# A change to a kernel

A Trainium2 kernel in Tile for eight cores. Each change is traced through the code before it is run; then its result is given, and at the end why.

## The inputs

From the reference program:

~~~python
kernel_name = 'mk_seq_postln_d1_jaxref_r8_444841'
~~~

The reference program's inputs, by name, type and shape, before any split over the cores:

~~~text
L0_attn_x: bfloat16 [4, 1024, 128]
L0_attn_log_A_diag: bfloat16 [128, 16]
L0_attn_B_w: bfloat16 [16, 128]
L0_attn_C_w: bfloat16 [128, 16]
L0_attn_D_vec: bfloat16 [128]
L0_ffn_ln1_w: bfloat16 [128]
L0_ffn_ln1_b: bfloat16 [128]
L0_ffn_ln2_w: bfloat16 [128]
L0_ffn_ln2_b: bfloat16 [128]
L0_ffn_conv_w: bfloat16 [128, 1, 3]
L0_ffn_attn_w: bfloat16 [128, 384]
L0_ffn_proj_w: bfloat16 [128, 128]
L0_ffn_router_w: bfloat16 [128, 4]
L0_ffn_expert_wv: bfloat16 [4, 128, 1024]
L0_ffn_expert_proj: bfloat16 [4, 512, 128]
~~~

## The kernel

This version passes the check below. Parts that the changes do not touch are left out, as marked.

~~~python
import numpy as np
import concourse.bass as bass
import concourse.tile as tile
from concourse import mybir
F32 = mybir.dt.float32
BF = mybir.dt.bfloat16
ALU = mybir.AluOpType
ACTF = mybir.ActivationFunctionType
AX = mybir.AxisListType
EPS = 1e-5
S8 = float(1.0 / np.sqrt(8.0))
def input_shard_spec():
    return {"L0_attn_x": (("core_a", "core_b"), None, None)}
def _tables():
    p = np.arange(128)
    ident = np.eye(128, dtype=np.float32)
    l = np.arange(8)
    j = p // 16
    negpow = np.where(l[None] >= j[:, None], -(l[None] - j[:, None]), -1e30).astype(np.float32)
    wscale = -(7 - j)[:, None].astype(np.float32)
# ... lines 21 to 38 stand in the diff
    cst_np, dyn_np = _tables()
    V, A, G, T, S = nc.vector, nc.scalar, nc.gpsimd, nc.tensor, nc.sync
    x_in = ins["L0_attn_x"]
    out = outs[0]
    pid = nc.partition_id()
    par = pid % 2
    with (
        tc.tile_pool(name="cst", bufs=1) as cp,
        tc.tile_pool(name="work", bufs=2) as wp,
        tc.tile_pool(name="pt", bufs=6) as ppool,
        tc.tile_pool(name="big", bufs=2, space=bass.MemoryType.PSUM) as bigp,
        tc.tile_pool(name="acc", bufs=1, space=bass.MemoryType.PSUM) as accp,
        tc.tile_pool(name="mid", bufs=3, space=bass.MemoryType.PSUM) as midp,
    ):
        def sb(name, shape, dt=F32):
            return cp.tile(shape, dt, name=name)
        def big(name):
# ... lines 56 to 251 stand in the diff
        wkv = sb("wkv", [128, 384], BF)
        wq = sb("wq", [128, 256], BF)
        wq4 = wqkv[:].rearrange("d (k h t f) -> d k h t f", k=3, h=16, t=2)
        G.tensor_copy(out=wkv[:, 0:128], in_=wqkv[:, 128:256])
        G.tensor_copy(out=wkv[:, 256:384], in_=wqkv[:, 256:384])
        G.tensor_copy(out=wq[:, 0:128], in_=wqkv[:, 0:128])
        for k, dst in ((0, wq[:, 128:256]), (1, wkv[:, 128:256])):
            dv = dst.rearrange("d (h t f) -> d h t f", h=16, t=2)
            G.tensor_scalar(out=dv[:, :, 0, :], in0=wq4[:, k, :, 1, :], scalar1=-1.0, scalar2=None, op0=ALU.mult)
# ... lines 261 to 281 stand in the diff
                yield
            free[0] -= k
        def prep(a):
            s0, s1 = a * 256, a * 256 + 256
            fast = a == 0
            nm = "_%d" % a
            def wt(name, shape, dt=F32):
                return wp.tile(shape, dt, name=name + nm, tag=name)
            if fast:
                A.activation(hc[:, s0:s1], hT[:, s0:s1], ACTF.Copy, scale=convf[:, 0:1])
            else:
                G.tensor_scalar(out=hc[:, s0:s1], in0=hT[:, s0:s1], scalar1=convf[:, 0:1], scalar2=None, op0=ALU.mult)
                yield
            for t in (1, 2):
                V.scalar_tensor_tensor(out=hc[:, s0:s1], in0=hT[:, s0 + t:s1 + t], scalar=convf[:, t:t + 1], in1=hc[:, s0:s1], op0=ALU.mult, op1=ALU.add)
            V.tensor_copy(out=hcb[:, 0, s0:s1], in_=hc[:, s0:s1])
            (V if fast else G).tensor_sub(out=hcb[:, 1, s0:s1], in0=hc[:, s0:s1], in1=hcb[:, 0, s0:s1])
            if not fast:
                yield
            V.tensor_copy(out=hcq[:, a], in_=hcb[:, :, s0:s1].rearrange("d e (r p) -> d e r p", p=2)[:, :, :, bass.ds(par, 1)])
            yield from need(2)
            KQ = [mid("KQ%d_%d" % (a, t)) for t in range(2)]
            for t in range(2):
                for e in range(2):
                    T.matmul(KQ[t][:, 0:384], hcb[:, e, s0 + t * 128:s0 + t * 128 + 128], wkv[:], start=(e == 0), stop=(e == 1))
                for e in range(2):
                    T.matmul(KQ[t][:, 384:512], hcq[:, a, e], wq[:, t * 128:t * 128 + 128], start=(e == 0), stop=(e == 1), skip_group_check=True)
            yield
            XK = XKs[a % 2]
            t1 = wt("t1", [128, 2, 16, 8])
            t2 = wt("t2", [128, 2, 16, 8])
            kf = wt("kf", [128, 3, 16, 8])
            u1 = wt("u1", [128, 16, 8])
            u2 = wt("u2", [128, 16, 8])
            hd = lambda ap: ap.rearrange("p (h d) -> p h d", d=8)
            bc = lambda ap: ap.unsqueeze(1).to_broadcast([128, 16, 8])
            vv = [hd(KQ[b][:, 256:384]) for b in range(2)]
            for b in range(2):
                V.tensor_tensor(out=t1[:, b], in0=hd(KQ[b][:, 0:128]), in1=bc(ck4[:, 2 * a + b]), op=ALU.mult)
                V.tensor_tensor(out=t2[:, b], in0=hd(KQ[b][:, 128:256]), in1=bc(sk4[:, 2 * a + b]), op=ALU.mult)
                V.tensor_tensor(out=(u1, u2)[b][:], in0=hd(KQ[b][:, 384:512]), in1=bc((cq4, sq4)[b][:, a]), op=ALU.mult)
                A.copy(out=Vst[:, 2 * a + b, :, 0:8], in_=vv[b])
            E = V if fast else G
            E.tensor_add(out=kf[:, 0:2], in0=t1[:], in1=t2[:])
            E.tensor_add(out=kf[:, 2], in0=u1[:], in1=u2[:])
            for b in range(2):
                V.tensor_sub(out=Vst[:, 2 * a + b, :, 8:16], in0=vv[b], in1=Vst[:, 2 * a + b, :, 0:8])
            free[0] += 2
            yield
# ... lines 331 to 337 stand in the diff
                G.tensor_mul(out=sq[:, 2], in0=kf[:, 2], in1=kf[:, 2])
            A.copy(out=XK2[:, :, 0:24].rearrange("p x (s d) -> p x s d", d=8)[:, :, 0:3:2], in_=kf2.unsqueeze(2).to_broadcast([128, 32, 2, 8]))
# ... lines 340 to 358 stand in the diff
            yield
            if not fast:
                yield
            yield from need(1)
            kt = mid("kt%d" % a, BF)
            for m in range(4):
                for b in range(2):
                    T.transpose(kt[:, m * 256 + b * 128:m * 256 + b * 128 + 128], XK[:, b, 4 * m:4 * m + 4, :].rearrange("p h r -> p (h r)"), identb[:])
            yield
            V.tensor_copy(out=Kst[:, :, s0:s1], in_=kt[:].rearrange("p (m k) -> p m k", m=4))
            free[0] += 1
            yield from need(1)
            qt = mid("qt%d" % a, BF)
            for m in range(4):
                T.transpose(qt[:, m * 128:m * 128 + 128], XK[:, 2, 4 * m:4 * m + 4, :].rearrange("p h r -> p (h r)"), identb[:])
# ... lines 374 to 389 stand in the diff
            rs = wp.tile([128, 1], F32, name="rs" + nm, tag="rs")
            V.bn_stats(out=s6[:], in_=src)
# ... lines 392 to 403 stand in the diff
            a, P, banks = st["a"], st["P"], st["banks"]
            fresh = a not in accs
            if fresh:
                accs[a] = accp.tile([128, 512], F32, name="O%d" % a, tag="O")
                left[a] = 16 * (2 * a + 2)
            O = accs[a]
            for b in range(2):
                for h, kind, col in banks[b]:
                    for (i, c) in ([(2 * a + 1, col), (2 * a, col + 128)] if kind == "d" else [(kind, col)]):
                        left[a] -= 1
                        T.matmul(O[:, h * 17:h * 17 + 17], P[:, b, c:c + 128], Vst[:, i, h, :],
                                 start=fresh, stop=left[a] == 0, skip_group_check=True)
                        fresh = False
            if left[a] == 0:
                got[a] = norm(a, O)
        def qk(st):
            a, banks = st["a"], st["banks"]
            sp = st["sp"] = big("s%d_%s" % (a, "_".join(str(t) for t in banks[0])))
            for z, (_, kind, _) in enumerate(banks[0]):
                for (off, i, qlo) in ([(64, 2 * a + 1, 64), (128, 2 * a, 0)] if kind == "d" else [(0, kind, 0)]):
                    for b in range(2):
                        h, _, col = banks[b][z]
                        m, g = h // 4, h % 4
                        c0 = b * 512 + col + off
                        T.matmul(sp[:, c0:c0 + 128 - qlo], Kst[32 * g:32 * g + 32, m, i * 128:(i + 1) * 128],
                                 Qst[32 * g:32 * g + 32, m, a * 128 + qlo:a * 128 + 128], start=True, stop=True)
        fold = lambda ap: ap.rearrange("p b (h c) -> p (b h) c", h=2)
        def expo(st):
            a, banks = st["a"], st["banks"]
            sp3 = st["sp"][:].rearrange("p (b k) -> p b k", b=2)
            kinds = [t[1] for t in banks[0]]
            nd = st["nd"] = kinds.count("d")
            n = sum(256 if k == "d" else 128 for k in kinds)
            if nd == 0:
                P = ppool.tile([128, 2, 512], BF, name="P%d_%s" % (a, "_".join(str(t) for t in banks[0])), tag="P")
                A.activation(P[:, :, 0:n], sp3[:, :, 0:n], ACTF.Exp, scale=S8)
            else:
                r = nd % 2
                P = PD[3 * r + nrot[r] % 3]
                nrot[r] += 1
                if nd == 2:
                    A.activation(fold(P[:])[:, :, 64:256], fold(sp3)[:, :, 64:256], ACTF.Exp, scale=S8)
                else:
                    A.activation(P[:, :, 64:n], sp3[:, :, 64:n], ACTF.Exp, scale=S8)
            st["P"] = P
        def msk(st):
            P = st["P"]
            if st["nd"] == 2:
                ap = fold(P[:])[:, :, 64:192]
                V.tensor_tensor(out=ap, in0=ap, in1=maskb[:].unsqueeze(1).to_broadcast([128, 4, 128]), op=ALU.min)
            elif st["nd"] == 1:
                ap = P[:, :, 64:192]
                V.tensor_tensor(out=ap, in0=ap, in1=maskb[:].unsqueeze(1).to_broadcast([128, 2, 128]), op=ALU.min)
        pipe = []
        def phase(new):
            pipe.append(new)
            for fn, st in zip((qk, expo, msk, pv), pipe[::-1]):
                if st is not None:
                    fn(st)
            del pipe[:-3]
        def steps(a):
            out = []
            for mm in range(0, 4, 2):
                for gp in range(2):
                    hs = [[4 * mm + 2 * gp + b, 4 * mm + 4 + 2 * gp + b] for b in range(2)]
                    both = [[(hs[b][0], "d", 0), (hs[b][1], "d", 256)] for b in range(2)]
                    if a == 0:
                        out.append(both)
                    elif a == 1:
                        for e in range(2):
                            out.append([[(hs[b][e], "d", 0), (hs[b][e], 0, 256), (hs[b][e], 1, 384)] for b in range(2)])
                    elif a == 2:
                        for e in range(2):
                            out.append([[(hs[b][e], i, 128 * i) for i in range(4)] for b in range(2)])
                        out.append(both)
                    else:
                        for e in range(2):
                            out.append([[(hs[b][e], i, 128 * i) for i in range(4)] for b in range(2)])
                            out.append([[(hs[b][e], "d", 0), (hs[b][e], 4, 256), (hs[b][e], 5, 384)] for b in range(2)])
            return out
# ... lines 484 to 486 left out
        def norm(a, O):
            O3 = O[:, 0:272].rearrange("p (h e) -> p h e", e=17)
            rl = wp.tile([128, 16], F32, name="rl%d" % a, tag="rl")
            V.reciprocal(out=rl[:], in_=O3[:, :, 16])
            ys = wp.tile([128, 16, 8], F32, name="ys%d" % a, tag="ys")
            V.tensor_reduce(out=ys[:], in_=O3[:, :, 0:16].rearrange("p h (t d) -> p h d t", t=2), axis=AX.X, op=ALU.add)
            V.tensor_tensor(out=ys[:], in0=ys[:], in1=rl[:].unsqueeze(2).to_broadcast([128, 16, 8]), op=ALU.mult)
            if dbg: dbg("ys%d" % a, ys[:].rearrange("p h d -> p (h d)"))
            return ys
        def tail(a):
            while a not in got:
                yield
# ... lines 499 to 501 left out
            def wt(name, shape, dt=F32):
                return wp.tile(shape, dt, name="%s_%d" % (name, a), tag=name)
            yield from need(1)
            t0 = mid("t0_%d" % a)
            T.transpose(t0[:, 0:128], ys[:].rearrange("p h d -> p (h d)"), ident)
            yield
            yT = wt("yT", [128, 128])
            V.tensor_copy(out=yT[:], in_=t0[:, 0:128])
            yield
            T.matmul(t0[:, 128:256], yT[:], projf[:], start=True, stop=True)
            yield
            x2 = wt("x2", [128, 128])
            V.tensor_add(out=x2[:], in0=t0[:, 128:256], in1=x1q[:, a])
            free[0] += 1
            if dbg: dbg("x2_%d" % a, x2[:])
            mu, rs = layer_stats(x2[:], "a%d" % a)
            yield
            xs = wt("xs", [128, 128])
            yield
            h2 = wt("h2", [128, 128])
            V.tensor_scalar(out=h2[:], in0=x2[:], scalar1=mu, scalar2=rs, op0=ALU.subtract, op1=ALU.mult)
            E.tensor_mul(out=h2[:], in0=h2[:], in1=ln2f[:, 0:128])
            E.tensor_add(out=h2[:], in0=h2[:], in1=ln2f[:, 128:256])
            h2b = wt("h2b", [128, 128], BF)
            G.tensor_copy(out=h2b[:], in_=h2[:])
            G.tensor_add(out=xs[:], in0=x2[:], in1=x1q[:, a])
            yield
            yield from need(1)
            t1 = mid("t1_%d" % a)
            T.transpose(t1[:, 0:128], h2[:], ident)
            yield
            hTt = wt("hTt", [128, 128])
            V.tensor_copy(out=hTt[:], in_=t1[:, 0:128])
            yield
            T.matmul(t1[:, 128:132], hTt[:], rtf[:], start=True, stop=True)
            yield
            mx = wt("mx", [128, 1])
            V.tensor_reduce(out=mx[:], in_=t1[:, 128:132], axis=AX.X, op=ALU.max)
            mk = wt("mk", [128, 4])
            V.tensor_scalar(out=mk[:], in0=t1[:, 128:132], scalar1=mx[:], scalar2=None, op0=ALU.is_ge)
            free[0] += 1
            hb4 = wt("hb4", [128, 4, 128], BF)
            for e in range(4):
                V.tensor_scalar(out=hb4[:, e], in0=h2b[:], scalar1=mk[:, e:e + 1], scalar2=None, op0=ALU.mult)
            yield
            yield from need(1)
            hm_ps = mid("hm%d" % a, BF)
            for e in range(4):
                T.transpose(hm_ps[:, e * 128:(e + 1) * 128], hb4[:, e], identb[:])
            yield
            hm = wt("hms", [128, 4, 128], BF)
            V.tensor_copy(out=hm[:].rearrange("p e t -> p (e t)"), in_=hm_ps[:, 0:512])
            free[0] += 1
            yield
            yield from need(2)
            gv = [mid("g%d" % a), mid("v%d" % a)]
            for part in range(2):
                for ft in range(4):
                    f0 = part * 512 + ft * 128
                    for e in range(4):
                        T.matmul(gv[part][:, ft * 128:(ft + 1) * 128], wv[:, e, f0:f0 + 128], hm[:, e], start=(e == 0), stop=(e == 3))
                    if ft % 2 == 1:
                        yield
                if part == 0:
                    th = wt("th", [128, 512])
                    A.activation(th[:], gv[0][:], ACTF.Tanh, scale=0.5)
            V.scalar_tensor_tensor(out=th[:], in0=th[:], scalar=1.0, in1=gv[0][:], op0=ALU.add, op1=ALU.mult)
            ac = wt("ac", [128, 4, 128], BF)
            V.scalar_tensor_tensor(out=ac[:].rearrange("p f t -> p (f t)"), in0=th[:], scalar=0.5, in1=gv[1][:], op0=ALU.mult, op1=ALU.mult)
            free[0] += 2
            yield
            yield
            yield from need(1)
            po = mid("po%d" % a)
            for ft in range(4):
                T.matmul(po[:], ac[:, ft], ep[:, ft].rearrange("p e c -> p (e c)"), start=(ft == 0), stop=(ft == 3))
            yield
            for e in range(4):
                V.scalar_tensor_tensor(out=xs[:], in0=po[:, e * 128:(e + 1) * 128], scalar=mk[:, e:e + 1], in1=xs[:], op0=ALU.mult, op1=ALU.add)
            free[0] += 1
            mu, rs = layer_stats(xs[:], "b%d" % a)
            yield
            yield
            V.tensor_scalar(out=ob[:, a], in0=xs[:], scalar1=mu, scalar2=rs, op0=ALU.subtract, op1=ALU.mult)
        def advance(gens, times=1):
            for _ in range(times):
# ... lines 588 to 601 stand in the diff
                for g in list(gens):
                    if g in gone or next(g, "end") == "end":
                        gone.add(g)
                        gens.remove(g)
            for a in range(4):
                while a and pr[a] not in gone:
                    work([pr[a]])
                bg = list(plan[a])
                for banks in steps(a):
                    phase({"a": a, "banks": banks})
                    work(bg)
            for _ in range(3):
                phase(None)
                work(bg)
# ... lines 616 to 621 stand in the diff
            cc.remote_dma_broadcast_einops(ev[:], ob[:].rearrange("p a d -> p (a d)"), remote_sem=recv, repeat="R p f -> S p R f")
            cc.wait_inc(recv, 16, acquire=[ev[:]])
        ov = out[:, :, :].rearrange("b (a q p) d -> q b p a d", a=4, p=2)
        evv = ev[:].rearrange("q (b p) (a d) -> q b p a d", p=2, a=4)
        for b in range(4):
            for p in range(2):
                (S if p else A).dma_start(out=ov[:, b, p], in_=evv[:, b, p])
def kernel(tc, ins, outs):
    body(tc, ins, outs)
~~~

## The check

Each version is built for the chip and then run in the instruction-level simulator with its race detector on. The run must end, and the outputs must be finite and agree with the reference within bounds. A version can fail by a data race, a semaphore race, a deadlock, NaN or inf, wrong values, a read of memory that it has not written, or a refusal by the build. The simulator fills memory that was never written with NaN and refuses most reads of bytes that still belong to an earlier tile. Tile gives a tile its slot at its first write; tiles of one tag take their slots in the order in which the code first writes them, while other ready work may be reordered; a deadlock over slots is found when the kernel is built.

## Change 1, to the kernel above

~~~diff
--- before.py
+++ after.py
@@ -21,18 +21,18 @@
     d16 = (p[:, None] % 16 == np.arange(16)[None]).astype(np.float32)
     negl = -np.broadcast_to(l[None] + 1.0, (128, 8)).astype(np.float32)
     d8 = (p[:, None] // 16 == np.arange(8)[None]).astype(np.float32)
+    cst = np.concatenate([negpow, wscale, d16, negl, d8], 1).astype(np.float32)
     inv = 1.0 / 10000.0 ** (np.arange(0, 8, 2, dtype=np.float64) / 8)
     inv = np.concatenate([inv, inv])
     def rope(t):
         fr = t[..., None] * inv
         return [np.cos(fr).reshape(128, -1), np.sin(fr).reshape(128, -1)]
     ck = rope(p[:, None] + 128 * np.arange(8)[None])
-    cst = np.concatenate([ident, negpow, wscale, d16, negl, d8] + ck, 1).astype(np.float32)
     u = np.arange(64)
     dyn = []
     for par in (0, 1):
         msk = np.where(p[:, None] <= 2 * u[None] + par, 3e38, 0.0)
-        dyn.append(np.concatenate([msk] + rope(256 * np.arange(4)[None] + 2 * p[:, None] + par), 1))
+        dyn.append(np.concatenate([msk] + rope(256 * np.arange(4)[None] + 2 * p[:, None] + par) + ck, 1))
     return cst, np.stack(dyn).reshape(256, -1).astype(np.float32)
 def body(tc, ins, outs, dbg=None):
     nc = tc.nc
@@ -56,196 +56,152 @@
             return bigp.tile([128, 1024], F32, name=name, tag="big")
         def mid(name, dt=F32):
             return midp.tile([128, 512 if dt == F32 else 1024], dt, name=name, tag="mid")
+        sched = tc.manual_schedule()
+        sched.__enter__()
+        dma = lambda q, dst, src: q.dma_start(out=dst, in_=src)
         xt = sb("xt", [128, 1024], BF)
-        S.dma_start(out=xt[:], in_=x_in[0].rearrange("(c l) d -> c (l d)", l=8))
-        rows = sb("rows", [64, 128], BF)
-        V.memset(rows[:], 0.0)
         lA = sb("lA", [128, 16], BF)
         Cw = sb("Cw", [128, 16], BF)
-        A.dma_start(out=lA[:], in_=ins["L0_attn_log_A_diag"][:, :])
-        A.dma_start(out=Cw[:], in_=ins["L0_attn_C_w"][:, :])
-        S.dma_start(out=rows[0:16, :], in_=ins["L0_attn_log_A_diag"][:, :].flatten().rearrange("(g r) -> g r", g=16))
-        S.dma_start(out=rows[16:32, :], in_=ins["L0_attn_C_w"][:, :].flatten().rearrange("(g r) -> g r", g=16))
-        S.dma_start(out=rows[32:48, :], in_=ins["L0_attn_B_w"][:, :])
-        S.dma_start(out=rows[48:49, :], in_=ins["L0_attn_D_vec"][:].unsqueeze(0))
-        S.dma_start(out=rows[49:50, :], in_=ins["L0_ffn_ln1_w"][:].unsqueeze(0))
-        S.dma_start(out=rows[50:51, :], in_=ins["L0_ffn_ln1_b"][:].unsqueeze(0))
+        rows = sb("rows", [48, 128], BF)
+        rows2 = sb("rows2", [3, 128], BF)
         cst = sb("cst", [128, cst_np.shape[1]])
-        A.dma_start(out=cst[:], in_=nc.inline_tensor(cst_np, name="cst_t")[:, :])
         convw = sb("convw", [128, 3], BF)
-        A.dma_start(out=convw[:], in_=ins["L0_ffn_conv_w"][:, 0, :])
         wqkv = sb("wqkv", [128, 384], BF)
-        S.dma_start(out=wqkv[:], in_=ins["L0_ffn_attn_w"][:, :])
-        dyn = sb("dyn", [128, 128])
+        dyn = sb("dyn", [128, dyn_np.shape[1]])
+        projw = sb("projw", [128, 128], BF)
+        rtw = sb("rtw", [128, 4], BF)
+        ln2wb = sb("ln2wb", [128, 256], BF)
+        wv = sb("wv", [128, 4, 1024], BF)
+        ep = sb("ep", [128, 4, 4, 128], BF)
         dyn_d = nc.inline_tensor(dyn_np, name="dyn_t")
-        S.dma_start(out=dyn[:], in_=dyn_d[bass.ds(par * 128, 128), :])
-        projw = sb("projw", [128, 128], BF)
-        S.dma_start(out=projw[:], in_=ins["L0_ffn_proj_w"][:, :])
-        rtw = sb("rtw", [128, 4], BF)
-        S.dma_start(out=rtw[:], in_=ins["L0_ffn_router_w"][:, :])
-        ln2wb = sb("ln2wb", [128, 256], BF)
-        S.dma_start(out=ln2wb[:, 0:128], in_=ins["L0_ffn_ln2_w"][:].partition_broadcast(128))
-        S.dma_start(out=ln2wb[:, 128:256], in_=ins["L0_ffn_ln2_b"][:].partition_broadcast(128))
-        wv = sb("wv", [128, 4, 1024], BF)
-        S.dma_start(out=wv[:], in_=ins["L0_ffn_expert_wv"][:, :, :].rearrange("e c f -> c e f"))
-        ep = sb("ep", [128, 4, 4, 128], BF)
+        fold16 = lambda t: t.flatten().rearrange("(g r) -> g r", g=16)
+        dma(S, xt[:], x_in[0].rearrange("(c l) d -> c (l d)", l=8))
+        dma(A, lA[:], ins["L0_attn_log_A_diag"][:, :])
+        dma(S, rows[0:16, :], ins["L0_attn_B_w"][:, :])
+        dma(A, cst[:], nc.inline_tensor(cst_np, name="cst_t")[:, :])
+        dma(S, rows[16:32, :], fold16(ins["L0_attn_log_A_diag"][:, :]))
+        dma(S, rows[32:48, :], fold16(ins["L0_attn_C_w"][:, :]))
+        dma(A, Cw[:], ins["L0_attn_C_w"][:, :])
+        dma(S, rows2[0:1, :], ins["L0_attn_D_vec"][:].unsqueeze(0))
+        dma(S, rows2[1:2, :], ins["L0_ffn_ln1_w"][:].unsqueeze(0))
+        dma(S, rows2[2:3, :], ins["L0_ffn_ln1_b"][:].unsqueeze(0))
+        dma(S, convw[:], ins["L0_ffn_conv_w"][:, 0, :])
+        dma(S, wqkv[:], ins["L0_ffn_attn_w"][:, :])
+        dma(S, dyn[:], dyn_d[bass.ds(par * 128, 128), :])
+        dma(S, projw[:], ins["L0_ffn_proj_w"][:, :])
+        dma(S, rtw[:], ins["L0_ffn_router_w"][:, :])
+        dma(S, ln2wb[:, 0:128], ins["L0_ffn_ln2_w"][:].partition_broadcast(128))
+        dma(S, ln2wb[:, 128:256], ins["L0_ffn_ln2_b"][:].partition_broadcast(128))
+        dma(S, wv[:], ins["L0_ffn_expert_wv"][:, :, :].rearrange("e c f -> c e f"))
         for e in range(4):
-            S.dma_start(out=ep[:, :, e, :], in_=ins["L0_ffn_expert_proj"][e].rearrange("(t f) c -> f t c", t=4))
+            dma(S, ep[:, :, e, :], ins["L0_ffn_expert_proj"][e].rearrange("(t f) c -> f t c", t=4))
         o = [0]
         def take(n):
             r = cst[:, o[0]:o[0] + n]
             o[0] += n
             return r
-        ident, negpow, wscale, d16, negl, d8, cosk, sink = take(128), take(8), take(1), take(16), take(8), take(8), take(64), take(64)
+        negpow, wscale, d16, negl, d8 = take(8), take(1), take(16), take(8), take(8)
+        ident_t = sb("ident", [128, 128])
+        ident = ident_t[:]
+        G.memset(ident, 0.0)
+        G.affine_select(out=ident, in_=ident, compare_op=ALU.not_equal, fill=1.0, base=0, pattern=[[-1, 128]], channel_multiplier=1)
         identb = sb("identb", [128, 128], BF)
+        warm = sb("warm", [128, 512], BF)
+        V.memset(warm[:], 0.0)
+        Zb = sb("Zb", [128, 240], BF)
+        V.memset(Zb[:], 0.0)
+        Bz = sb("Bz", [128, 129])
+        V.memset(Bz[:, 0:1], 0.0)
+        dec = sb("dec", [128, 16, 128])
+        V.memset(dec[:, :, 0:1], 0.0)
+        hT = sb("hT", [128, 1026])
+        V.memset(hT[:, 0:2], 0.0)
+        Vst = sb("Vst", [128, 8, 16, 17], BF)
+        V.memset(Vst[:, :, :, 16:17], 1.0)
         V.tensor_copy(out=identb[:], in_=ident)
-        d16b = sb("d16b", [128, 16], BF)
-        V.tensor_copy(out=d16b[:], in_=d16)
-        maskb = sb("maskb", [128, 128], BF)
-        G.tensor_copy(out=maskb[:].rearrange("p (t u) -> p t u", t=2), in_=dyn[:, 0:64].unsqueeze(1).to_broadcast([128, 2, 64]))
         epsc = sb("epsc", [128, 2])
         G.memset(epsc[:, 0:1], -0.5)
-        pt_ps = mid("pt_ps", BF)
-        T.transpose(pt_ps[:, 0:64], rows[:], identb[0:64, 0:64])
-        P32 = sb("P32", [128, 64])
-        V.tensor_copy(out=P32[:], in_=pt_ps[:, 0:64])
-        Zb = sb("Zb", [128, 240], BF)
-        G.memset(Zb[:], 0.0)
-        V.tensor_copy(out=Zb[:, 112:128], in_=pt_ps[:, 32:48])
-        convf = sb("convf", [128, 3])
-        G.tensor_copy(out=convf[:], in_=convw[:])
-        lw1, lb1 = P32[:, 49:50], P32[:, 50:51]
+        heat = [accp.tile([128, 512], F32, name="heat", tag="O")]
+        def warmup(n):
+            for _ in range(n):
+                T.matmul(heat[0][:], warm[:, 0:128], warm[:], start=True, stop=True)
+        warmup(8)
         rep = sb("rep", [128, 2, 8, 16], BF)
         V.tensor_copy(out=rep[:, 0], in_=lA[:].unsqueeze(1).to_broadcast([128, 8, 16]))
-        G.tensor_copy(out=rep[:, 1], in_=Cw[:].unsqueeze(1).to_broadcast([128, 8, 16]))
         ec_ps = mid("ec_ps", BF)
         T.transpose(ec_ps[:, 0:128], rep[:, 0].rearrange("p a b -> p (a b)"), identb[:])
-        T.transpose(ec_ps[:, 128:256], rep[:, 1].rearrange("p a b -> p (a b)"), identb[:])
+        xT_ps = mid("xT_ps", BF)
+        for l in range(8):
+            T.transpose(xT_ps[:, l * 128:(l + 1) * 128], xt[:, l * 128:(l + 1) * 128], identb[:])
+        pt_ps = mid("pt_ps", BF)
+        T.transpose(pt_ps[:, 0:48], rows[:], identb[0:48, 0:48])
         ET = sb("ET", [128, 128])
         A.activation(ET[:], ec_ps[:, 0:128], ACTF.Exp)
-        CT = sb("CT", [128, 128])
-        V.tensor_copy(out=CT[:], in_=ec_ps[:, 128:256])
+        Gf = sb("Gf", [128, 128])
+        A.activation(Gf[:], ET[:], ACTF.Exp, scale=wscale)
+        W = sb("W", [128, 128, 16])
+        def make_w(q):
+            V.tensor_tensor(out=W[:, 32 * q:32 * q + 32], in0=Gf[:, 32 * q:32 * q + 32].unsqueeze(2).to_broadcast([128, 32, 16]),
+                            in1=d16.unsqueeze(1).to_broadcast([128, 32, 16]), op=ALU.mult)
+        XT = sb("XT", [128, 8, 128], BF)
+        V.tensor_copy(out=XT[:].rearrange("p a b -> p (a b)"), in_=xT_ps[:])
+        V.tensor_copy(out=Zb[:, 112:128], in_=pt_ps[:, 0:16])
+        make_w(0)
+        P32 = sb("P32", [128, 32])
+        A.copy(out=P32[:], in_=pt_ps[:, 16:48])
         E2 = sb("E2", [128, 16])
         A.activation(E2[:], P32[:, 0:16], ACTF.Exp)
         C2 = P32[:, 16:32]
-        Gf = sb("Gf", [128, 128])
-        A.activation(Gf[:], ET[:], ACTF.Exp, scale=wscale)
-        Ghl = sb("Ghl", [128, 2, 128], BF)
-        V.tensor_copy(out=Ghl[:, 0], in_=Gf[:])
-        V.tensor_sub(out=Ghl[:, 1], in0=Gf[:], in1=Ghl[:, 0])
-        W = sb("W", [128, 2, 128, 16], BF)
-        for h, eng in ((0, V), (1, V)):
-            eng.tensor_tensor(out=W[:, h], in0=Ghl[:, h].unsqueeze(2).to_broadcast([128, 128, 16]),
-                              in1=d16b[:].unsqueeze(1).to_broadcast([128, 128, 16]), op=ALU.mult)
         A8 = sb("A8", [128, 16])
         A.activation(A8[:], E2[:], ACTF.Exp, scale=-8.0)
-        dec = sb("dec", [128, 16, 128])
-        G.tensor_copy(out=dec[:], in_=A8[:].unsqueeze(2).to_broadcast([128, 16, 128]))
-        G.memset(dec[:, :, 0:1], 0.0)
+        bt_ps = mid("bt_ps")
+        for j in range(8):
+            T.matmul(bt_ps[:, 0:128], Zb[:, 112 - 16 * j:240 - 16 * j], XT[:, j], start=(j == 0), stop=(j == 7))
+        def make_dec(q):
+            A.copy(out=dec[:, 4 * q:4 * q + 4, 1:128], in_=A8[:, 4 * q:4 * q + 4].unsqueeze(2).to_broadcast([128, 4, 127]))
+        A.copy(out=Bz[:, 1:129], in_=bt_ps[:, 0:128])
+        make_dec(0)
+        Bt, Bs = Bz[:, 1:129], Bz[:, 0:128]
+        make_w(1)
+        make_w(2)
+        make_w(3)
+        V.tensor_copy(out=rep[:, 1], in_=Cw[:].unsqueeze(1).to_broadcast([128, 8, 16]))
+        T.transpose(ec_ps[:, 128:256], rep[:, 1].rearrange("p a b -> p (a b)"), identb[:])
+        T.transpose(pt_ps[:, 64:67], rows2[:], identb[0:3, 0:3])
+        P3 = sb("P3", [128, 3])
+        A.copy(out=P3[:], in_=pt_ps[:, 64:67])
+        lw1, lb1 = P3[:, 1:2], P3[:, 2:3]
+        CT = sb("CT", [128, 128])
+        A.copy(out=CT[:], in_=ec_ps[:, 128:256])
         a2 = sb("a2", [128, 16, 8])
         G.tensor_tensor(out=a2[:], in0=E2[:].unsqueeze(2).to_broadcast([128, 16, 8]),
                         in1=negl.unsqueeze(1).to_broadcast([128, 16, 8]), op=ALU.mult)
-        A.activation(a2[:], a2[:], ACTF.Exp)
-        G.tensor_tensor(out=a2[:], in0=a2[:], in1=C2.unsqueeze(2).to_broadcast([128, 16, 8]), op=ALU.mult)
-        CA = sb("CA", [128, 16, 8, 8])
-        G.tensor_tensor(out=CA[:].rearrange("p g l d -> p (g l) d"),
-                        in0=a2[:].rearrange("p g l -> p (g l)").unsqueeze(2).to_broadcast([128, 128, 8]),
-                        in1=d8.unsqueeze(1).to_broadcast([128, 128, 8]), op=ALU.mult)
-        M = sb("M", [128, 16, 8, 8])
-        ETv = ET[:].rearrange("p (g d) -> p g d", d=8).unsqueeze(2).to_broadcast([128, 16, 8, 8])
-        CTv = CT[:].rearrange("p (g d) -> p g d", d=8).unsqueeze(2).to_broadcast([128, 16, 8, 8])
-        npv = negpow.unsqueeze(1).unsqueeze(3).to_broadcast([128, 16, 8, 8])
-        V.tensor_tensor(out=M[:], in0=ETv, in1=npv, op=ALU.mult)
-        A.activation(M[:], M[:], ACTF.Exp)
-        V.tensor_tensor(out=M[:], in0=M[:], in1=CTv, op=ALU.mult)
+        D1 = sb("D1", [128, 1])
+        G.tensor_scalar(out=D1[:], in0=P3[:, 0:1], scalar1=1.0, scalar2=None, op0=ALU.add)
         dgf = sb("dgf", [128, 128])
-        D1 = sb("D1", [128, 1])
-        G.tensor_scalar(out=D1[:], in0=P32[:, 48:49], scalar1=1.0, scalar2=None, op0=ALU.add)
         G.tensor_scalar(out=dgf[:], in0=ident, scalar1=D1[:], scalar2=None, op0=ALU.mult)
         dg = sb("dg", [128, 2, 128], BF)
         G.tensor_copy(out=dg[:, 0], in_=dgf[:])
         G.tensor_sub(out=dg[:, 1], in0=dgf[:], in1=dg[:, 0])
-        xT_ps = mid("xT_ps", BF)
-        for l in range(8):
-            T.transpose(xT_ps[:, l * 128:(l + 1) * 128], xt[:, l * 128:(l + 1) * 128], identb[:])
-        XT = sb("XT", [128, 8, 128], BF)
-        A.copy(out=XT[:, 0:4].rearrange("p a b -> p (a b)"), in_=xT_ps[:, 0:512])
-        V.tensor_copy(out=XT[:, 4:8].rearrange("p a b -> p (a b)"), in_=xT_ps[:, 512:1024])
-        bt_ps = mid("bt_ps")
-        for j in range(8):
-            T.matmul(bt_ps[:, 0:128], Zb[:, 112 - 16 * j:240 - 16 * j], XT[:, j], start=(j == 0), stop=(j == 7))
-        Bt = sb("Bt", [128, 128])
-        A.copy(out=Bt[:], in_=bt_ps[:, 0:128])
-        Bs = sb("Bs", [128, 2, 129], BF)
-        G.memset(Bs[:, :, 0:1], 0.0)
-        V.tensor_copy(out=Bs[:, 0, 1:129], in_=bt_ps[:, 0:128])
-        V.tensor_sub(out=Bs[:, 1, 1:129], in0=bt_ps[:, 0:128], in1=Bs[:, 0, 1:129])
-        H = sb("H", [128, 16, 128])
-        for half in range(2):
-            U = big("U%d" % half)
-            for gg in range(8):
-                g = half * 8 + gg
-                w = lambda h: W[:, h, g * 8:(g + 1) * 8, :].rearrange("p a b -> p (a b)")
-                us = U[:, gg * 128:(gg + 1) * 128]
-                T.matmul(us, w(0), Bs[:, 0, 0:128], start=True, stop=False)
-                T.matmul(us, w(0), Bs[:, 1, 0:128], start=False, stop=False)
-                T.matmul(us, w(1), Bs[:, 0, 0:128], start=False, stop=True)
-            for q in range(2):
-                g0 = half * 8 + q * 4
-                V.tensor_tensor_scan(out=H[:, g0:g0 + 4].rearrange("p a b -> p (a b)"),
-                                     data0=dec[:, g0:g0 + 4].rearrange("p a b -> p (a b)"),
-                                     data1=U[:, q * 512:(q + 1) * 512], initial=0.0, op0=ALU.mult, op1=ALU.add)
-        y = big("y")
-        y4 = y[:].rearrange("p (g l d) -> p g l d", g=16, l=8)
-        for b in range(2):
-            T.matmul(y[:, b * 512:(b + 1) * 512], Bt[:], M[:, 8 * b:8 * b + 8].rearrange("p g l d -> p (g l d)"), start=True, stop=False, skip_group_check=True)
-        for l in range(8):
-            for h in range(2):
-                for b in range(2):
-                    T.matmul(y4[:, 8 * b:8 * b + 8, l, :], XT[:, l], dg[:, h, 64 * b:64 * b + 64], start=False, stop=False, skip_group_check=True)
-        for g in range(16):
-            T.matmul(y[:, g * 64:(g + 1) * 64], H[:, g], CA[:, g].rearrange("p l d -> p (l d)"), start=False, stop=(g in (7, 15)), skip_group_check=True)
-        if dbg: dbg("y", y[:])
-        st = sb("st", [128, 8, 6])
-        mv = sb("mv", [128, 8, 2])
-        for l in range(8):
-            V.bn_stats(out=st[:, l], in_=y4[:, :, l, :])
-        for l in range(8):
-            V.bn_aggr(out=mv[:, l], in_=st[:, l])
-        r = sb("r", [128, 4, 8])
-        G.tensor_scalar(out=r[:, 0], in0=mv[:, :, 1], scalar1=1.0 + EPS, scalar2=EPS * EPS, op0=ALU.mult, op1=ALU.add)
-        G.tensor_tensor(out=r[:, 1], in0=r[:, 0], in1=epsc[:, 0:1].to_broadcast([128, 8]), op=ALU.pow)
-        V.scalar_tensor_tensor(out=r[:, 2], in0=mv[:, :, 0], scalar=-1.0, in1=r[:, 1], op0=ALU.mult, op1=ALU.mult)
-        h1 = sb("h1", [128, 8, 128])
-        for l in range(8):
-            src = y4[:, :, l, :]
-            dst = h1[:, l].rearrange("p (g d) -> p g d", d=8)
-            if l % 2 == 0:
-                V.tensor_scalar(out=dst, in0=src, scalar1=r[:, 1, l:l + 1], scalar2=r[:, 2, l:l + 1], op0=ALU.mult, op1=ALU.add)
-            else:
-                A.activation(dst, src, ACTF.Identity, scale=r[:, 1, l:l + 1], bias=r[:, 2, l:l + 1])
-        G.tensor_scalar(out=r[:, 3], in0=mv[:, :, 1], scalar1=EPS, scalar2=None, op0=ALU.add)
-        ir = sb("ir", [128, 2, 8])
-        G.tensor_tensor(out=ir[:, 0], in0=r[:, 3], in1=epsc[:, 0:1].to_broadcast([128, 8]), op=ALU.pow)
-        V.reciprocal(out=ir[:, 1], in_=r[:, 1])
-        V.tensor_tensor(out=ir[:, 0], in0=ir[:, 0], in1=ir[:, 1], op=ALU.mult)
-        x1 = sb("x1", [128, 8, 128])
-        for l in range(8):
-            G.tensor_scalar(out=x1[:, l], in0=h1[:, l], scalar1=ir[:, 0, l:l + 1], scalar2=None, op0=ALU.mult)
-        x1q = sb("x1q", [128, 4, 128])
-        x1p = x1[:].rearrange("c (l p) d -> c l p d", p=2)
-        for a in range(4):
-            S.dma_start(out=x1q[:, a, :], in_=x1p[32 * a:32 * a + 32, :, bass.ds(par, 1), :])
-        hT = sb("hT", [128, 1026])
-        G.memset(hT[:, 0:2], 0.0)
-        tp = big("tp")
-        for l in range(8):
-            T.transpose(tp[:, l * 128:(l + 1) * 128], h1[:, l], ident)
-        hTv = hT[:, 2:1026].rearrange("d (c l) -> d l c", l=8)
-        tpv = tp[:].rearrange("d (l c) -> d l c", l=8)
-        V.tensor_scalar(out=hTv[:, 0:4], in0=tpv[:, 0:4], scalar1=lw1, scalar2=lb1, op0=ALU.mult, op1=ALU.add)
-        A.activation(hTv[:, 4:8], tpv[:, 4:8], ACTF.Identity, scale=lw1, bias=lb1)
-        if dbg: dbg("hT", hT[:, 2:1026])
+        A.activation(a2[:], a2[:], ACTF.Exp)
+        G.tensor_tensor(out=a2[:], in0=a2[:], in1=C2.unsqueeze(2).to_broadcast([128, 16, 8]), op=ALU.mult)
+        CA = sb("CA", [128, 16, 8, 8])
+        def make_ca(h):
+            G.tensor_tensor(out=CA[:, 8 * h:8 * h + 8].rearrange("p g l d -> p (g l) d"),
+                            in0=a2[:, 8 * h:8 * h + 8].rearrange("p g l -> p (g l)").unsqueeze(2).to_broadcast([128, 64, 8]),
+                            in1=d8.unsqueeze(1).to_broadcast([128, 64, 8]), op=ALU.mult)
+        make_ca(0)
+        M = sb("M", [128, 8, 128])
+        def make_m(l0):
+            for l in range(l0, l0 + 4):
+                A.activation(M[:, l], ET[:], ACTF.Exp, scale=negpow[:, l:l + 1])
+            G.tensor_tensor(out=M[:, l0:l0 + 4], in0=M[:, l0:l0 + 4], in1=CT[:].unsqueeze(1).to_broadcast([128, 4, 128]), op=ALU.mult)
+        make_dec(1)
+        make_m(0)
+        make_dec(2)
+        make_m(4)
+        make_dec(3)
+        make_ca(1)
         hc = sb("hc", [128, 1024])
         hcb = sb("hcb", [128, 2, 1024], BF)
         hcq = sb("hcq", [128, 4, 2, 128], BF)
@@ -261,21 +217,117 @@
             G.tensor_copy(out=dv[:, :, 1, :], in_=wq4[:, k, :, 0, :])
         Kst = sb("Kst", [128, 4, 1024], BF)
         Qst = sb("Qst", [128, 4, 512], BF)
-        Vst = sb("Vst", [128, 8, 16, 17], BF)
-        G.memset(Vst[:], 1.0)
         XKs = []
         for i in range(2):
             XK = sb("XK%d" % i, [128, 3, 16, 32], BF)
             G.memset(XK[:, 0:2, :, 24:32], 1.0)
             G.memset(XK[:, 2, :, 24:32], 0.0)
             XKs.append(XK)
-        ones = sb("ones", [128, 128])
+        ones = sb("ones", [128, 128], BF)
         G.memset(ones[:], 1.0 / 256.0)
+        convf = sb("convf", [128, 3])
+        G.tensor_copy(out=convf[:], in_=convw[:])
+        maskb = sb("maskb", [128, 128], BF)
+        G.tensor_copy(out=maskb[:].rearrange("p (t u) -> p t u", t=2), in_=dyn[:, 0:64].unsqueeze(1).to_broadcast([128, 2, 64]))
+        cosk, sink = dyn[:, 128:192], dyn[:, 192:256]
         mk2 = sb("mk2", [128, 16])
         ck4 = cosk.rearrange("p (t d) -> p t d", d=8)
         sk4 = sink.rearrange("p (t d) -> p t d", d=8)
         cq4 = dyn[:, 64:96].rearrange("p (a d) -> p a d", d=8)
         sq4 = dyn[:, 96:128].rearrange("p (a d) -> p a d", d=8)
+        projf = sb("projf", [128, 128])
+        G.tensor_copy(out=projf[:], in_=projw[:])
+        rtf = sb("rtf", [128, 4])
+        G.tensor_copy(out=rtf[:], in_=rtw[:])
+        ln2f = sb("ln2f", [128, 256])
+        G.tensor_copy(out=ln2f[:], in_=ln2wb[:])
+        PD = []
+        for i in range(6):
+            t = sb("PD%d" % i, [128, 2, 512], BF)
+            zv = t[:].rearrange("p b (h c) -> p (b h) c", h=2)
+            G.memset(zv[:, :, 0:64] if i < 3 else t[:, :, 0:64], 0.0)
+            PD.append(t)
+        H = sb("H", [128, 16, 128])
+        y = big("y")
+        y4 = y[:].rearrange("p (g l d) -> p g l d", g=16, l=8)
+        M4 = M[:].rearrange("p l (g d) -> p g l d", d=8)
+        U = [mid("U%d" % q) for q in range(3)]
+        def ustep(q):
+            if q == 3:
+                U.append(mid("U3"))
+            for k in range(4):
+                g = 4 * q + k
+                T.matmul(U[q][:, k * 128:(k + 1) * 128], W[:, g * 8:(g + 1) * 8, :].rearrange("p a b -> p (a b)"), Bs, start=True, stop=True)
+            V.tensor_tensor_scan(out=H[:, 4 * q:4 * q + 4].rearrange("p a b -> p (a b)"),
+                                 data0=dec[:, 4 * q:4 * q + 4].rearrange("p a b -> p (a b)"),
+                                 data1=U[q][:], initial=0.0, op0=ALU.mult, op1=ALU.add)
+        def hca(q):
+            for g in range(4 * q, 4 * q + 4):
+                T.matmul(y[:, g * 64:(g + 1) * 64], H[:, g], CA[:, g].rearrange("p l d -> p (l d)"), start=False, stop=(g in (7, 15)), skip_group_check=True)
+        ustep(0)
+        ustep(1)
+        ustep(2)
+        for l in range(8):
+            for h in range(2):
+                for b in range(2):
+                    T.matmul(y4[:, 8 * b:8 * b + 8, l, :], XT[:, l], dg[:, h, 64 * b:64 * b + 64], start=(l == 0 and h == 0), stop=False, skip_group_check=True)
+        ustep(3)
+        for b in range(2):
+            for l0 in (0, 4):
+                T.matmul(y4[:, 8 * b:8 * b + 8, l0:l0 + 4, :], Bt, M4[:, 8 * b:8 * b + 8, l0:l0 + 4, :], start=False, stop=False, skip_group_check=True)
+        hca(0)
+        hca(1)
+        hca(2)
+        hca(3)
+        if dbg: dbg("y", y[:])
+        st = sb("st", [128, 8, 2, 6])
+        mv = sb("mv", [128, 8, 2])
+        ysb = sb("ysb", [128, 16, 8, 8])
+        tab = sb("tab", [128, 2])
+        A.activation(tab[:, 0:1], epsc[:, 0:1], ACTF.Square)
+        A.activation(tab[:, 1:2], tab[:, 0:1], ACTF.Sqrt)
+        for l in range(8):
+            V.bn_stats(out=st[:, l, 0], in_=y4[:, 0:8, l, :])
+        A.copy(out=ysb[:, 8:16].rearrange("p g l d -> p (g l d)"), in_=y[:, 512:1024])
+        for l in range(8):
+            V.bn_stats(out=st[:, l, 1], in_=ysb[:, 8:16, l, :])
+        A.copy(out=ysb[:, 0:8].rearrange("p g l d -> p (g l d)"), in_=y[:, 0:512])
+        for l in range(8):
+            V.bn_aggr(out=mv[:, l], in_=st[:, l])
+        var = sb("var", [128, 2, 8])
+        V.tensor_scalar(out=var[:, 0], in0=mv[:, :, 1], scalar1=1.0 + EPS, scalar2=EPS * EPS, op0=ALU.mult, op1=ALU.add)
+        V.tensor_scalar(out=var[:, 1], in0=mv[:, :, 1], scalar1=EPS, scalar2=None, op0=ALU.add)
+        r = sb("r", [128, 2, 8])
+        A.activation(r[:], var[:], ACTF.Sqrt)
+        V.reciprocal(out=r[:], in_=r[:])
+        h1 = sb("h1", [128, 8, 128])
+        ysl = lambda l: ysb[:, :, l, :]
+        for l in range(8):
+            (G if l in (2, 5, 7) else V).tensor_scalar(out=h1[:, l].rearrange("p (g d) -> p g d", d=8), in0=ysl(l), scalar1=mv[:, l, 0:1], scalar2=r[:, 0, l:l + 1], op0=ALU.subtract, op1=ALU.mult)
+        tp = big("tp")
+        for l in range(8):
+            T.transpose(tp[:, l * 128:(l + 1) * 128], h1[:, l], ident)
+        hTv = hT[:, 2:1026].rearrange("d (c l) -> d l c", l=8)
+        tpv = tp[:].rearrange("d (l c) -> d l c", l=8)
+        def evac(a):
+            c = slice(32 * a, 32 * a + 32)
+            if a == 0:
+                V.tensor_scalar(out=hTv[:, :, c], in0=tpv[:, :, c], scalar1=lw1, scalar2=lb1, op0=ALU.mult, op1=ALU.add)
+            else:
+                A.activation(hTv[:, :, c], tpv[:, :, c], ACTF.Identity, scale=lw1, bias=lb1)
+        for a in range(4):
+            evac(a)
+        A.activation(tab[:, 1:2], tab[:, 0:1], ACTF.Exp)
+        x1 = sb("x1", [128, 8, 128])
+        x1q = sb("x1q", [128, 4, 128])
+        x1p = x1[:].rearrange("c (l p) d -> c l p d", p=2)
+        def residual():
+            for l in range(8):
+                G.tensor_scalar(out=x1[:, l].rearrange("p (g d) -> p g d", d=8), in0=ysl(l), scalar1=mv[:, l, 0:1], scalar2=r[:, 1, l:l + 1], op0=ALU.subtract, op1=ALU.mult)
+                if l % 2:
+                    yield
+            for a in range(4):
+                S.dma_start(out=x1q[:, a, :], in_=x1p[32 * a:32 * a + 32, :, bass.ds(par, 1), :])
         free = [3]
         def need(k):
             while free[0] < k:
@@ -331,7 +383,7 @@
             kf2 = kf[:, 0:2].rearrange("p b h d -> p (b h) d")
             XK2 = XK[:, 0:2].rearrange("p b h r -> p (b h) r")
             sq = wt("sq", [128, 3, 16, 8])
-            n2 = wt("n2", [128, 3, 16])
+            n2 = wt("n2", [128, 16])
             if fast:
                 A.activation(sq[:], kf[:], ACTF.Square)
             else:
@@ -340,19 +392,22 @@
             A.copy(out=XK[:, 2, :, 0:16].rearrange("p h (s d) -> p h s d", d=8), in_=kf[:, 2].unsqueeze(2).to_broadcast([128, 16, 2, 8]))
             if not fast:
                 yield
-            nb = 0 if fast else 2
-            V.tensor_reduce(out=n2[:, nb:3], in_=sq[:, nb:3], axis=AX.X, op=ALU.add)
             if fast:
+                n2k = sb("n2k", [128, 2, 16], BF)
+                with nc.allow_low_precision("the softmax shift need not be exact"):
+                    V.tensor_reduce(out=n2k[:], in_=sq[:, 0:2], axis=AX.X, op=ALU.add)
                 yield from need(1)
                 kp = mid("kp")
-                T.matmul(kp[:, 0:16], ones[:], n2[:, 0], start=True, stop=False)
-                T.matmul(kp[:, 0:16], ones[:], n2[:, 1], start=False, stop=True)
+                T.matmul(kp[:, 0:16], ones[:], n2k[:, 0], start=True, stop=False)
+                T.matmul(kp[:, 0:16], ones[:], n2k[:, 1], start=False, stop=True)
+            V.tensor_reduce(out=n2[:], in_=sq[:, 2], axis=AX.X, op=ALU.add)
+            if fast:
                 V.tensor_copy(out=mk2[:], in_=kp[:, 0:16])
                 free[0] += 1
             E.tensor_sub(out=XK2[:, :, 8:16], in0=kf2, in1=XK2[:, :, 0:8])
             E.tensor_sub(out=XK[:, 2, :, 16:24], in0=kf[:, 2], in1=XK[:, 2, :, 0:8])
             sh = wt("sh", [128, 16])
-            V.tensor_mul(out=sh[:], in0=n2[:, 2], in1=mk2[:])
+            V.tensor_mul(out=sh[:], in0=n2[:], in1=mk2[:])
             shi = wt("shi", [128, 16], mybir.dt.int32)
             V.tensor_scalar(out=shi[:], in0=sh[:].bitcast(mybir.dt.int32), scalar1=0.5, scalar2=float(0x1FBD1DF5), op0=ALU.mult, op1=ALU.add)
             V.tensor_scalar(out=XK[:, 2, :, 24], in0=shi[:].bitcast(F32), scalar1=-0.9, scalar2=30.0, op0=ALU.mult, op1=ALU.add)
@@ -374,16 +429,9 @@
             yield
             V.tensor_copy(out=Qst[:, :, a * 128:a * 128 + 128], in_=qt[:, 0:512].rearrange("p (m k) -> p m k", m=4))
             free[0] += 1
-        projf = sb("projf", [128, 128])
-        G.tensor_copy(out=projf[:], in_=projw[:])
-        rtf = sb("rtf", [128, 4])
-        G.tensor_copy(out=rtf[:], in_=rtw[:])
-        ln2f = sb("ln2f", [128, 256])
-        G.tensor_copy(out=ln2f[:], in_=ln2wb[:])
         ob = sb("ob", [128, 4, 128], BF)
         def rstd(dst, var):
-            G.tensor_scalar(out=dst, in0=var, scalar1=EPS, scalar2=None, op0=ALU.add)
-            G.tensor_tensor(out=dst, in0=dst, in1=epsc[:, 0:1], op=ALU.pow)
+            G.tensor_scalar(out=dst, in0=var, scalar1=EPS, scalar2=-0.5, op0=ALU.add, op1=ALU.pow)
         def layer_stats(src, nm):
             s6 = wp.tile([128, 6], F32, name="s6" + nm, tag="s6")
             m2 = wp.tile([128, 2], F32, name="m2" + nm, tag="m2")
@@ -392,12 +440,6 @@
             V.bn_aggr(out=m2[:], in_=s6[:])
             rstd(rs[:], m2[:, 1:2])
             return m2[:, 0:1], rs[:]
-        PD = []
-        for i in range(6):
-            t = sb("PD%d" % i, [128, 2, 512], BF)
-            zv = t[:].rearrange("p b (h c) -> p (b h) c", h=2)
-            G.memset(zv[:, :, 0:64] if i < 3 else t[:, :, 0:64], 0.0)
-            PD.append(t)
         nrot = [0, 0]
         accs, left, got = {}, {}, {}
         def pv(st):
@@ -588,14 +630,18 @@
                 for g in list(gens):
                     if next(g, "end") == "end":
                         gens.remove(g)
-        with tc.manual_schedule():
+        if True:
             pr = [prep(a) for a in range(4)]
             tl = [tail(a) for a in range(4)]
             first = [pr[0]]
             advance(first, 2)
+            res = [residual()]
             while first:
                 advance(first)
                 advance([pr[1]])
+                advance(res)
+            while res:
+                advance(res)
             plan = [[pr[1], pr[2]], [pr[2], tl[0], pr[3]], [pr[3], tl[0], tl[1]], [tl[0], tl[1], tl[2]]]
             gone = set()
             def work(gens):
@@ -616,6 +662,7 @@
             rest = [tl[3], tl[2], tl[1], tl[0]]
             while rest:
                 work(rest)
+        sched.__exit__(None, None, None)
         ev = sb("ev", [128, 8, 512], BF)
         with tc.collective(replica_groups=[list(range(8))], shared_outs=[ev[:]], sems=1) as cc:
             (recv,) = cc.sems
~~~

### Trace

1. Hunks in order.
   - Tables: `cst` loses `ident` and `ck`. `dyn` gains `ck`.
   - Set-up: `manual_schedule` is entered before the DMAs. `rows` becomes [48,128] in a new order and `rows2` [3,128] is new. `ident` is built on GpSimd. `heat` uses tag "O". `W` and `Bz` become fp32. `dec`, `CA` and `M` are made in pieces. `mid` tiles are ec_ps, xT_ps, pt_ps and bt_ps.
   - Vst and ones: the full memset of `Vst` goes, and `ones` becomes bf16. `projf`, `rtf`, `ln2f`, `PD` move up.
   - Core: U0 to U3 in `mid`; `y` and `tp` in `big`; `ysb`, `var`, `tab` are new. `residual()` becomes a generator.
   - prep: `n2` shrinks to [128,16] and `n2k` is bf16. `rstd` becomes one instruction.
   - Driver: `residual` is stepped, and the schedule is closed by `sched.__exit__`.

2. Tables. The `cst` columns are 8+1+16+8+8 = 41, and the takes are 8, 1, 16, 8, 8. The `dyn` row is 64+32+32+64+64 = 256. `cosk, sink = dyn[:, 128:192], dyn[:, 192:256]` lands on the two `ck` parts, and `cq4`, `sq4` keep 64:96 and 96:128. The reshape to 256 rows agrees with `bass.ds(par * 128, 128)`.

3. Rows. B_w sits at 0:16, log A at 16:32 and C at 32:48. `Zb[:, 112:128]` takes `pt_ps[:, 0:16]`, which is B. `P32` takes 16:48, so `P32[:, 0:16]` is log A and `C2` is C. Does the removed memset leave a hole? Three DMAs cover all 48 rows and three cover `rows2`. D, ln1_w and ln1_b become P3 columns 0, 1, 2, as `D1`, `lw1` and `lb1` use them.

4. `T.transpose(pt_ps[:, 64:67], rows2[:], identb[0:3, 0:3])` has an odd count of 2-byte elements. The Trainium skill's PSUM page says that such a transpose writes pairs as words, and that an odd count zeroes the half-word after the last element. Column 64 starts at byte 128, so the pairs are 64/65 and 66/67. Column 67 is never read, and `P3` reads 64:67. The values are right.

5. Is `ident` right? The affine value is p - j. Where it is non-zero the 0.0 stays; on the diagonal the fill is 1.0. `identb` copies it afterwards, and `ident` remains an AP for the later fp32 transposes.

6. Slots of `mid` (3), under written order. ec_ps, xT_ps and pt_ps take all three. Then bt_ps is first written while ec_ps and pt_ps still have transposes to come, later in the same PE stream. Does that close a cycle? xT_ps has its last access in `V.tensor_copy(out=XT...)`, written before bt_ps, and that copy needs nothing later. A slot comes from the free pool, so bt_ps can take xT_ps's. A strict rotation would make it wait for ec_ps, but Tile allocates from free slots. Before U0, the reads into `CT`, `P3` and `Bz` free all three. U0, U1, U2 fill them, and U3 is written after the scan of U0. By prep, every U has been scanned, which agrees with `free = [3]`.

7. Tags "big" and "O". `y` and `tp` take the two big slots. The first score tile needs `y` back; its last reads are the two `ysb` copies, well before. The residual reads `ysb`, not `y`. `heat` has no access after `warmup(8)`, so O0 gets the slot. The PSUM total stays 4+1+3 = 8 banks.

8. U and H. `W[:, g*8:(g+1)*8, :]` gives 128 columns, and q covers 32 a-values, which are groups 4q to 4q+3. `Bs = Bz[:, 0:128]` has the zero column first, so it is the shifted copy. `dec[:, :, 0:1]` is zeroed by V and 1:128 filled by `make_dec(q)`; q = 0 to 3 are all issued before `ustep(0)`. Each scan covers 4 groups in 512 columns, one bank.

9. Accumulation in `y`. For l=0, h=0, b=0 the start flag clears bank 0's bits; for b=1 it clears bank 1's. l=1, h=0 finds clear bits and overwrites; h=1 adds. The last trip, l=7, does the same, so all 512 columns per bank are set. Then `Bt` with `M4[..., l0:l0 + 4, :]` adds N = 8·4·8 = 256 columns, g-l-d on both sides. `hca` adds 64 columns per group. No second start occurs in these banks.

10. `M[:, l]` is exp(ET·negpow[:, l]) with a per-partition scale, then multiplied by `CT`. That is the old product in l-major layout. The -1e30 entries give exp of a huge negative number, which is 0, as before.

11. Statistics. V reads bank 0 of `y` while ACT copies bank 1: different banks. The second copy, of bank 0, meets V's earlier reads there, and Tile serializes a same-bank pair within a tensor. `bn_aggr` combines two records of 64 elements each. `var[:,0]` = v(1+EPS)+EPS² and `var[:,1]` = v+EPS; Sqrt and reciprocal give the old r[:,1] and the old product r·ir. x1 = (y-mean)·(v+EPS)^-0.5 matches. GpSimd's l = 2, 5, 7 read `ysb` in SBUF, which is legal.

12. `evac(a)` reads both banks of `tp`, on V for a=0 and ACT after. They share banks, so could they collide? The same per-tensor bank tracking orders them. prep(0) needs hT columns up to 257; evac(0) writes 2 to 257, and V zeroes 0:2.

13. Vst: column 16 gets 1.0, 0:8 comes from `A.copy` and 8:16 from `V.tensor_sub`. All 17 are written before `pv` reads them.

14. `n2k` is made once, under `allow_low_precision`; both kp operands are bf16 and 1/256 is exact. `mk2` only scales the softmax shift, which cancels between numerator and the ones column. `n2` is the reduction of `sq[:, 2]`, [128,16], with no yield added between `need(1)` and kp's read.

15. `rstd` computes (var+EPS)^-0.5 with immediates, the same value. `tab` reads only `epsc[:, 0:1]`, which is memset; 0.25 and 0.5 are finite. SBUF growth is small (`ysb` 4 KiB, `warm` 1 KiB, against removals such as `Ghl`).

16. Driver. `residual` yields four times, then issues the four x1q DMAs; `while res` finishes it before any tail reads `x1q`. It claims no `mid` slot, so `free` is not disturbed.

17. Weighing: no fault followed from the printed lines. The riskiest new access is bt_ps's slot while ec_ps and pt_ps are still live; the XT copy, written before it, frees xT_ps's bank. Second is the odd-width transpose, whose extra half-word nobody reads. The forecast is a pass.

Verdict before the run: it passes the check (chance of passing: 82 in 100).

### Result

The version was refused by the build.

~~~text
AssertionError: tensor_scalar on nc.gpsimd: op0=add and op1=pow must each be one of bypass, add, subtract, mult, max, min, is_equal, is_gt, is_ge, is_le, is_lt, the Pool engine's TENSOR_SCALAR op set (neuron-cc: NCC_IXCG966 "Instruction engine check failed (Pool)"; a bit-vector op pair is a Vector-engine-only form there, NCC_IBIR766). not_equal and the bit-vector ops run on nc.vector.tensor_scalar; divide, pow, mod and abs_max on neither engine's tensor_scalar
~~~

## Trying a fix

The build refuses a GpSimd `tensor_scalar` whose `op0` is add and whose `op1` is pow, because pow is not in that instruction's op set on either engine. The only printed line of that form is the new body of `rstd`, which the change fused from two instructions. Step 15 checked its value, (var+EPS)^-0.5, but not whether the instruction exists. The other printed GpSimd `tensor_scalar` calls use mult, add, or subtract with mult, all on the list. A repair can add EPS with `tensor_scalar` and take the power in another instruction. The passing kernel did so with a GpSimd `tensor_tensor` on `epsc[:, 0:1]`, which the change still sets to -0.5. Moving the fused line to `nc.vector` would be refused too, and a Sqrt on ScalarE would bring table switches between the Exp and Tanh work.

~~~diff
--- before.py
+++ after.py
@@ -432,5 +432,6 @@
         ob = sb("ob", [128, 4, 128], BF)
         def rstd(dst, var):
-            G.tensor_scalar(out=dst, in0=var, scalar1=EPS, scalar2=-0.5, op0=ALU.add, op1=ALU.pow)
+            G.tensor_scalar(out=dst, in0=var, scalar1=EPS, scalar2=None, op0=ALU.add)
+            G.tensor_tensor(out=dst, in0=dst, in1=epsc[:, 0:1], op=ALU.pow)
         def layer_stats(src, nm):
             s6 = wp.tile([128, 6], F32, name="s6" + nm, tag="s6")
~~~

Both instructions stood in the passing kernel with the same shapes, and `epsc[:, 0:1]` is written early, so the refusal should go. No tile or slot is added. The remaining risk lies in what the early refusal hid: the `mid` slot of `bt_ps` while `ec_ps` and `pt_ps` still have later writes, the three-column transpose, and `bn_aggr` over two records. None shows a fault in the printed lines, so a pass is more likely than not. Chance of passing: 77 in 100.

The patched version passed the check.

The pass confirms that `rstd` was the only line refused, and that the rest of the change builds and agrees with the reference in the simulator; the patched version was not run on a chip. The patch cures the fault, since `pow` no longer stands in a `tensor_scalar`. It gives up one small part of the change, the fusion of `rstd` into a single instruction. No other printed `tensor_scalar` needs mending.

## Why change 1 failed

The rule comes from the message: on `nc.gpsimd`, both `op0` and `op1` of a `tensor_scalar` must be in the listed set, whatever value they would compute. Before the change the `add` stood alone in its `G.tensor_scalar`, with `scalar2=None`, and the `pow` was a `G.tensor_tensor`, to which that list does not apply. Slots, banks and values play no part in the refusal.

The trace in hindsight. Step 15 went wrong. It says of `rstd` that it "computes (var+EPS)^-0.5 with immediates, the same value". The arithmetic is right, but the step did not ask whether Pool accepts `pow` in a `tensor_scalar`, as it does in a `tensor_tensor`. The printed hunk showed the signal: the removed lines kept `pow` in `G.tensor_tensor` with a tile of -0.5, and no other `tensor_scalar` in the printed code uses `pow`. The full list of ops stands only in the message.

Step 17 ranked the slot of `bt_ps` and the odd-width transpose as the riskiest places and never named the new op pair. Step 11 called the GpSimd operands legal because `ysb` is in SBUF and did not look at their ops, which happen to be on the list. The patched version differs from the failing one only in `rstd` and passes, which bears out the conclusions of steps 4 and 6 on the two places that step 17 feared.

To carry over. When a change fuses two instructions into one `tensor_scalar`, check each of `op0` and `op1` against what that engine accepts for that instruction. `pow` accepted in a Pool `tensor_tensor` is refused in a `tensor_scalar` on Pool or Vector.
